# A change to a kernel

A Trainium2 kernel in raw Bass. Each change is traced through the code before it is run; then its result is given, and at the end why.

## The inputs

From the reference program:

~~~python
kernel_name = 'mk_recurrent_d2_jaxref_r8_dc5f8d'
~~~

The reference program's inputs, by name, type and shape:

~~~text
L0_attn_x: float32 [2, 1024, 128]
L0_attn_WQ: float32 [128, 128]
L0_attn_WK: float32 [128, 128]
L0_attn_WV: float32 [128, 128]
L0_attn_WO: float32 [128, 128]
L0_ffn_gate: float32 [128, 8]
L0_ffn_experts_w1: float32 [8, 128, 512]
L0_ffn_experts_w2: float32 [8, 512, 128]
L0_ffn_experts_w3: float32 [8, 128, 512]
L1_attn_W_omega: float32 [128, 128]
L1_attn_b_omega: float32 [128]
L1_attn_log_scale: float32 [128]
L1_attn_ln_gamma: float32 [512]
L1_attn_ln_beta: float32 [512]
L1_attn_W1: float32 [256, 512]
L1_attn_b1: float32 [256]
L1_attn_W2: float32 [128, 256]
L1_attn_b2: float32 [128]
L1_ffn_router_w: float32 [128, 8]
L1_ffn_w0_kernel: float32 [8, 128, 688]
L1_ffn_w1_kernel: float32 [8, 128, 688]
L1_ffn_wo_kernel: float32 [8, 688, 128]
~~~

## The kernel

This version passes the check below. Parts that the changes do not touch are left out, as marked.

~~~python
from contextlib import ExitStack
import numpy as np
import concourse.bass as bass
from concourse import mybir
ALU = mybir.AluOpType
ACT = mybir.ActivationFunctionType
F32 = mybir.dt.float32
BF16 = mybir.dt.bfloat16
I32 = mybir.dt.int32
I16 = mybir.dt.int16
AX_X = mybir.AxisListType.X
P = 128
B, S, D = 2, 1024, 128
T = B * S
NT = T // P
H, DK = 16, 8
HG = 4
NG = B * (H // HG)
QT = S // P
E = 8
# ... lines 21 to 26 left out
G1, C1 = 8, 64
SLOTS1 = E * G1 * C1
# ... lines 29 to 35 left out
BIG = 3.0e38
EPS = 1e-5
W_META, ID_META = D, D + 1
SCALE = float(DK) ** -0.5
# ... lines 40 to 48 left out
HALF_PI = float(np.float32(np.pi / 2))
# ... lines 50 to 73 left out
CHOICE_STEPS = 13
POSITION_STEPS = 22
SPREAD_BANK = (1, 3, 0, 2)
SCATTER_AT, SCATTER_EVERY = 3 * EXP_UNITS + 20, 3
# ... lines 78 to 84 stand in the diff
    steps, due = [], []
    def count(step):
        steps.append(step)
        for d in due:
# ... lines 89 to 101 left out
def routing_step(k, pair):
    turn, rest = divmod(EXP_UNITS * (k - 1) + pair, 2)
# ... lines 104 to 110 left out
def all_plans():
# ... lines 112 to 126 left out
    for k in range(NG + 1):
        plan = []
        pair = 0
        for r in range(NS):
            exps = exp_steps(r) if k < NG else []
            for i, step in enumerate(exps):
# ... lines 133 to 135 left out
                plan += routing_step(k, pair)
# ... lines 137 to 139 left out
                if k == 0 and pair % 4 == 3 and pair < 16:
                    plan.append(("logits", pair // 4))
                pair += 1
# ... lines 143 to 164 left out
def build(nc, x, WQ, WK, WV, WO, gate, w1, w2, w3, WomT, b_om, log_scale, gamma, beta, W1T, b1, W2T, b2,
# ... lines 166 to 174 left out
    with ExitStack() as ctx:
# ... lines 176 to 183 left out
        ones_d = sb("ones_d", [P, P])
# ... lines 185 to 194 left out
        rt = sb("rt", [P, 11, NT, E])
# ... lines 196 to 202 left out
        AW, MW = 101 * 256, 66 * 256
        arena = sb("arena", [P, AW + MW])
        def region(at, words, dt=F32):
            a = arena[:, at:at + words]
            return a if dt is F32 else a.bitcast(dt)
# ... lines 208 to 213 left out
        spread_w = region(23808, HG * KR, BF16).rearrange("p (w j r) -> p w j r", w=2, j=HG)
        V = region(20480, NT * H * 9).rearrange("p (n h d) -> p n h d", n=NT, h=H)
        OT = region(22784, 1024)
        mrow = region(23808, 1024, BF16).rearrange("p (s t) -> p s t", s=2)
# ... lines 218 to 225 stand in the diff
        wo_sb = region(AW + 16384, P)
        A2 = AW
        w1_sb = region(A2, 4096)
        w3_sb = region(A2 + 4096, 4096)
# ... lines 230 to 237 left out
        assert o + 1024 <= AW + MW
# ... lines 239 to 244 left out
        pscale = region(A2 + 2048, 1024)
# ... lines 246 to 248 left out
        W1g = region(12416, 1024).rearrange("p (c o) -> p c o", c=4)
# ... lines 250 to 256 left out
        XT1 = region(A2 + 12288, E * 512).rearrange("p (e g c) -> p e g c", e=E, g=G1)
        oh = region(18112, 8 * 512).rearrange("p (n c) -> p n c", n=8)
        iota = region(25280, 512)
        dest = region(25792, E * 4, I32)
        assert 25792 + E * 4 <= AW
        sums = shared[:, 0:1024].rearrange("p (a t) -> p a t", a=2)
        vecs = sb("vecs", [P, 16])
# ... lines 264 to 269 left out
        banks = ctx.enter_context(nc.psum_tensor("banks", [P, 8, 512], F32))
        psE = banks[:, 0:4, :].rearrange("p (s a) c -> p s (a c)", s=2)
        psM = banks[:, 4:6, :]
        psO = banks[:, 6:8, :].rearrange("p a c -> p (a c)")
# ... lines 274 to 277 left out
        names = """sum_ps sum_sb ld_const bc_done rows_in half_ready sqrt0_in sqrt0_out ld_spread stacked_done sel_ps sel_a sel_d ld_proj ld_moe0 ld_posr ld_L1 pads_in pads1_in xn_ready xT_ps xT_sb proj_ps
            p1_done rem_done v_ps v_sb ld_gate lg_ps lg_sb selb_ready pre_ps pre_sb routed
            m_ready m_free e_ready e_free pv_done o_evac turned mp_ready mrow_ready
            aT_ps aT_sb s_ps s_done rows_ready scattered blkpos_ready a_ps a_sb g_ps u_ps
            sg_done hid_done w1_now w3_now y_ps y_done f_done gated ew_free om_ps om_done
# ... lines 283 to 289 stand in the diff
        qk_store = [sem(f"qk_store{i}") for i in range(B)]
        slot_in = [sem(f"slot_in{i}") for i in range(3)]
        xb_in = [sem(f"xb_in{i}") for i in range(XB0)]
# ... lines 293 to 301 left out
            def link(ins):
                count[0] += 1
                ins.then_inc(Z[name], 1)
                eng.wait_ge(Z[name], count[0])
            return link
        def over_tiles(a):
            return a.unsqueeze(1).to_broadcast([P, NT, E])
        def over_experts(a):
            return a.unsqueeze(2).to_broadcast([P, NT, E])
        @block.sync
        def _(sp):
# ... lines 313 to 327 left out
            sp.wait_ge(Z["gate_zero"], 1)
# ... lines 329 to 367 left out
            def load_results():
# ... lines 369 to 372 left out
                    tiles = slice(8 * c, 8 * c + 8)
                    sp.dma_start(ya[:, tiles, :], ys[0][c * S:(c + 1) * S, :].rearrange("(n p) d -> p n d", p=P)).then_inc(ld_y[c], 16)
                    sp.dma_start(yb[:, tiles, :], ys[0][T + c * S:T + (c + 1) * S, :].rearrange("(n p) d -> p n d", p=P)).then_inc(ld_y[c], 16)
# ... lines 376 to 381 stand in the diff
                    sp.wait_ge(Z["rows_in"], 16 * 9)
                for half in range(2):
                    sp.wait_ge(Z["mrow_ready"], 2 * g + half + 1)
# ... lines 385 to 401 left out
                    sp.dma_start(dest1[0:SLOTS1, :].rearrange("(p j) o -> p (j o)", p=P), ids[:, 2 * NT:4 * NT]).then_inc(Z["pads1_in"], 16)
                elif g == 5:
                    sp.dma_start(ys[1][0:2 * T, :], pad_rows[0:2 * T, 0:D]).then_inc(Z["pads1_in"], 16)
# ... lines 405 to 415 stand in the diff
            sp.dma_start(iota, bass.AP(pos_rows.tensor, 2 * S, [[0, P], [1, 512]])).then_inc(Z["ld_L1"], 16)
            sp.dma_start(W2T_sb, W2T.rearrange("(c p) o -> p c o", p=P)).then_inc(Z["ld_L1"], 16)
            sp.dma_start(b2_sb, bass.AP(b2.tensor, 0, [[0, P], [1, D]])).then_inc(Z["ld_L1"], 16)
            def load_expert(e):
                s = e % 2
                if e >= 2:
                    sp.wait_ge(Z["g1_ps"], HT * (e - 1))
# ... lines 423 to 431 left out
            for e in range(E):
                load_expert(e)
                if e == 3:
                    sp.wait_ge(Z["scattered"], 16 * 4 * NT)
                    sp.dma_start(dest, dest1[0:SLOTS1, :].rearrange("(p j) o -> p (j o)", p=P)).then_inc(Z["dest_in"], 16)
# ... lines 437 to 447 left out
        def _(pool):
            pool.memset(V, 1.0).then_inc(Z["v_ones"], 1)
            pool.memset(mpart[:, :, :], -BIG).then_inc(Z["mem_set"], 1)
# ... lines 451 to 457 left out
            def scatter_destinations():
                for a in range(2):
                    pool.wait_ge(Z["routed"], 2 + a)
                    for n in range(NT):
                        if NT * a + n >= 4:
                            pool.wait_ge(Z["hid1_done"], (2 * (NT * a + n) - 4) // 3)
# ... lines 464 to 483 left out
            pool.wait_ge(Z["disp_ps"], G1)
            for s in range(2):
                ins = pool.memset(hT1[0:P - TW, s, 5, :], 0.0)
            ins.then_inc(Z["tail_zero"], 1)
            scatter_destinations()
            pool.wait_ge(Z["dest_in"], 16)
            for e in range(E):
                pool.wait_ge(Z["y1_done"], e + 1)
# ... lines 492 to 496 left out
        def _(act):
# ... lines 498 to 509 left out
            def across_copy(c):
                act.wait_ge(Z["xT_ps"], c + 1)
                act.copy(xnT[:, 512 * c:512 * c + 512], psM[:, 0, :]).then_inc(Z["xT_sb"], 1)
            across_copy(0)
            for c in range(4):
# ... lines 515 to 526 left out
                act.copy(V[:, 4 * c:4 * c + 4, :, 0:DK],
                         psM[:, 1, :].rearrange("p (n h d) -> p n h d", n=4, h=H)).then_inc(Z["v_sb"], 1)
# ... lines 529 to 533 left out
            act.activation(rs[:, 3, 0:2], rstd[:, 1, 0:2], ACT.Exp)
# ... lines 535 to 576 left out
            for k in range(NG + 1):
                for step in PLANS[k]:
                    if step[0] == "exp":
# ... lines 580 to 585 left out
                        act.activation(Pr[:, r % 4, heads[0]:heads[-1] + 1, 0:n],
                                       ring_e[e % 3][:, 0:len(heads) * n].rearrange("p (j c) -> p j c", j=len(heads)), ACT.Exp,
                                       scale=SCALE).then_inc(Z["e_free"], 1)
                        e += 1
                    elif step[0] == "counts":
                        act.wait_ge(Z["gates_d"], 1)
                        act.activation(rs[:, 3, :], rs[:, 2, :], ACT.Exp).then_inc(Z["gates_exp"], 1)
# ... lines 593 to 595 left out
                        if g >= 1:
                            act.wait_ge(Z["turned"], 2 * (g - 1) + half + 1)
                        act.copy(OT[:, 512 * half:512 * half + 512], O).then_inc(Z["o_evac"], 1)
                    elif step[0] == "experts0":
# ... lines 600 to 615 stand in the diff
                act.copy(xnT[:, 512 * c:512 * c + 512], psM[:, c % 2, :]).then_inc(Z["xT_sb"], 1)
            act.wait_ge(Z["gates_d"], 2)
            act.activation(rt[:, 1, :, :], rt[:, 1, :, :], ACT.Exp).then_inc(Z["gates_exp"], 1)
            for g in range(G1):
                act.wait_ge(Z["disp_ps"], g + 1)
                act.copy(XT1[:, :, g, :], psM[:, g % 2, :].rearrange("p (e c) -> p e c", e=E)).then_inc(Z["disp_sb"], 1)
            def gelu1(e, k):
                act.wait_ge(Z["g1_ps"], HT * e + k + 1)
                if not isinstance(e, int) or HT * e + k >= 2:
                    act.wait_ge(Z["hid1_done"], HT * e + k - 1)
                act.activation(act1[HP[k], k % 2, :], psE[0:HS[k][1], k % 2, 0:512],
                               ACT.Gelu_apprx_tanh).then_inc(Z["act1_done"], 1)
            for e in range(E):
                for k in range(HT):
                    gelu1(e, k)
                    if (e, k) == (2, 1):
                        act.wait_ge(Z["phi_ready"], 1)
                        act.activation(sinT, tmpB, ACT.Sin).then_inc(Z["sin_done"], 1)
                        act.activation(tmpA, tmpB, ACT.Abs).then_inc(Z["abs_ready"], 1)
                    elif (e, k) == (3, 1):
                        act.wait_ge(Z["abs_ready"], 1)
                        act.activation(cosT, tmpA, ACT.Sin, bias=vecs[:, 13:14], scale=-1.0).then_inc(Z["trig_done"], 1)
# ... lines 638 to 645 left out
                    elif (e, k) == (7, 1):
                        act.wait_ge(Z["sum_ps"], 1)
                        act.copy(sums[:, 0, :], psO[:, 0:512]).then_inc(Z["sum_sb"], 1)
            act.wait_ge(Z["sum_ps"], 2)
            act.copy(sums[:, 1, :], psO[:, 512:1024]).then_inc(Z["sum_sb"], 1)
            sqrt_of(3)
            for c in range(4):
                act.wait_ge(Z["rb_ps"], c + 1)
                act.copy(cosT[:, 512 * c:512 * c + 512], psO[:, 512 * (c % 2):512 * (c % 2) + 512]).then_inc(Z["rb_sb"], 1)
            for u in range(8):
                c, o = divmod(u, 2)
                act.wait_ge(Z["h1_pre"], u + 1)
                act.activation(h1g[:, o, 512 * c:512 * c + 512], h1g[:, o, 512 * c:512 * c + 512], ACT.Gelu,
                               bias=vecs[:, 14 + o:15 + o]).then_inc(Z["h1_act"], 1)
# ... lines 660 to 663 left out
        def _(dve):
            link = chain(dve, "dve_chain")
            def norm_moments(b):
# ... lines 667 to 673 left out
                dve.tensor_scalar(rstd[:, 0, tiles], mv[:, tiles, 1], EPS, None, ALU.add).then_inc(Z["sqrt_in"], 1)
            def norm_rows(b):
# ... lines 676 to 682 left out
                ins.then_inc(Z["xn1_ready"], 1)
            def root(var, times):
                dve.tensor_scalar(rstd[:, 0, :], var, EPS, None, ALU.add).then_inc(Z["sqrt_in"], 1)
                dve.wait_ge(Z["sqrt_out"], times)
                refine(slice(0, NT))
            def refine(tiles):
# ... lines 689 to 692 left out
                link(dve.tensor_scalar(t, t, -0.5, 1.5, ALU.mult, ALU.add))
# ... lines 694 to 703 left out
            R = [rt[:, i, :, :] for i in range(11)]
            r_ = [rs[:, i, :] for i in range(8)]
            tileS = [C[:, C_DUMP:C_DUMP + NT], C[:, C_DUMP + NT:C_DUMP + 2 * NT]]
            dve.memset(gate_sb[:, :, :], 0.0).then_inc(Z["gate_zero"], 1)
# ... lines 708 to 710 left out
            def moments(b):
# ... lines 712 to 719 left out
                dve.tensor_scalar(rstd[:, 0, tiles], mv[:, tiles, 1], EPS, None, ALU.add).then_inc(Z["sqrt0_in"], 1)
# ... lines 721 to 788 left out
            def choice0():
# ... lines 790 to 793 left out
                yield dve.tensor_tensor(sel_b[:, 0, :, :], R[2], R[3], ALU.add).then_inc(Z["selb_ready"], 1)
                yield dve.tensor_tensor(r_[2], r_[1], r_[0], ALU.subtract).then_inc(Z["gates_d"], 1)
            def positions0():
# ... lines 797 to 830 left out
                yield from picked_steps(r_[6], R[2], R[8])
                yield from picked_steps(r_[7], R[3], R[8])
                dve.tensor_copy(posn[:, 0, :], r_[6])
                yield dve.tensor_copy(posn[:, 1, :], r_[7]).then_inc(Z["routed"], 1)
                c40 = cmp[:, :].rearrange("p (j e) -> p j e", e=E)
                yield begin(dve.tensor_tensor(c40, C[:, C_BLK:C_BLK + NB0].unsqueeze(2).to_broadcast([P, NB0, E]),
                                              blk_f[:, 1, 0:E].unsqueeze(1).to_broadcast([P, NB0, E]), ALU.is_ge))
                after()
                yield begin(dve.tensor_reduce(blk_f[:, 3, :], c40, AX_X, ALU.add))
# ... lines 840 to 884 left out
            def combine(sem_, value, c):
                tiles = slice(8 * c, 8 * c + 8)
                dve.wait_ge(sem_, value)
                dve.tensor_tensor(ya[:, tiles, :], ya[:, tiles, :], yb[:, tiles, :], ALU.add).then_inc(Z["f_done"], 1)
            def finish(layer, c):
# ... lines 890 to 892 left out
                return dve.tensor_tensor(x1[:, tiles, :], x1[:, tiles, :], ya[:, tiles, :], ALU.add)
            choice, positions = choice0(), positions0()
            unit = 0
            dve.wait_ge(Z["mem_set"], 2)
            def unit_ready():
                dve.wait_ge(Z["m_ready"], unit + 1)
                return ring_m[unit % 4]
            for k in range(-1, NG + 1):
                for step in PLANS[k]:
                    if step[0] == "p1":
                        _, g, heads, i, half = step
                        n = min(512, (i + 1) * P - 512 * half)
                        ps = unit_ready()
                        part = mpart[:, :, :].rearrange("p (j i) h -> p j i h", j=HG)[:, heads[0]:heads[-1] + 1, i, half]
# ... lines 907 to 913 stand in the diff
                        ins.then_inc(Z["m_free"], 1)
                        unit += 1
                    elif step[0] == "logits":
                        c = step[1]
                        ps = unit_ready()
                        dve.tensor_copy(rt[:, 0, 4 * c:4 * c + 4, :], ps[:, 0:4 * E].rearrange("p (n e) -> p n e", e=E)).then_inc(Z["lg_sb"], 1)
                        dve.wait_ge(Z["lg_sb"], c + 1)
                        dve.sem_inc(Z["m_free"], 1)
                        unit += 1
# ... lines 923 to 926 left out
                    elif step[0] == "counts":
                        ps = unit_ready()
                        dve.tensor_copy(R[5], ps[:, 0:128].rearrange("p (n e) -> p n e", e=E))
                        dve.tensor_copy(R[6], ps[:, 256:384].rearrange("p (n e) -> p n e", e=E)).then_inc(Z["pre_sb"], 1)
                        dve.wait_ge(Z["pre_sb"], 1)
                        dve.sem_inc(Z["m_free"], 1)
                        unit += 1
                    elif step[0] == "negmax":
# ... lines 935 to 938 left out
                        dve.wait_ge(Z["m_free"], unit)
# ... lines 940 to 944 left out
                    elif step[0] == "maxrow":
                        _, g, half = step
                        ps = unit_ready()
                        if g >= 2:
                            dve.wait_ge(mrow_in[half], 64 * (g - 1))
                        dve.tensor_copy(mrow[:, g % 2, 512 * half:512 * half + 512], ps).then_inc(Z["mrow_ready"], 1)
                        dve.wait_ge(Z["mrow_ready"], 2 * g + half + 1)
                        dve.sem_inc(Z["m_free"], 1)
                        unit += 1
                    elif step[0] == "turn":
                        _, g, half = step
                        b, hq = divmod(g, H // HG)
                        ps = unit_ready().rearrange("p (n j c) -> p n j c", n=4, j=HG)
                        dve.wait_ge(Z["m_free"], unit)
                        link(dve.reciprocal(rc[:, :, :], ps[:, :, :, DK]))
                        n0 = QT * b + 4 * half
                        dve.tensor_tensor(attn[:, n0:n0 + 4, 32 * hq:32 * hq + 32].rearrange("p n (j d) -> p n j d", j=HG),
                                          ps[:, :, :, 0:DK], rc[:, :, :].unsqueeze(3).to_broadcast([P, 4, HG, DK]),
                                          ALU.mult).then_inc(Z["m_free"], 1)
                        unit += 1
# ... lines 965 to 968 left out
                    elif step[0] == "attn_turn":
                        c = step[1]
                        dve.tensor_copy(attnT0[:, 512 * c:512 * c + 512], unit_ready()).then_inc(Z["aT0_sb"], 1)
                        dve.wait_ge(Z["aT0_sb"], c + 1)
                        dve.sem_inc(Z["m_free"], 1)
                        unit += 1
                    elif step[0] == "attn_out":
                        c = step[1]
                        dve.tensor_copy(s_sb[:, 4 * c:4 * c + 4, :], unit_ready().rearrange("p (n d) -> p n d", d=D)).then_inc(Z["m_free"], 1)
                        unit += 1
                    elif step[0] == "finish":
                        if step[1] == 0:
                            dve.wait_ge(Z["m_free"], unit)
                            dve.wait_ge(Z["ld_posr"], 16)
                        link(finish(0, step[1]))
                    elif step[0] == "norm":
                        (norm_moments, norm_rows)[step[1]](0)
                    elif step[0] == "x_turn":
                        c = step[1]
                        dve.tensor_copy(xnT[:, 512 * c:512 * c + 512], unit_ready()).then_inc(Z["xT0_sb"], 1)
                        dve.wait_ge(Z["xT0_sb"], c + 1)
                        dve.sem_inc(Z["m_free"], 1)
                        unit += 1
                    elif step[0] == "logits1":
                        dve.tensor_copy(R[0][:, 0:QT, :], unit_ready()[:, 0:QT * E].rearrange("p (n e) -> p n e", e=E)).then_inc(Z["m_free"], 1)
                        unit += 1
            assert next(choice, None) is None and next(positions, None) is None
            dve.wait_ge(Z["s_done"], 2)
            for c in range(2, 4):
# ... lines 998 to 1011 stand in the diff
            link(dve.tensor_reduce(r_[0], R[0], AX_X, ALU.max))
            dve.tensor_tensor(R[1], R[0], over_experts(r_[0]), ALU.subtract).then_inc(Z["gates_d"], 1)
            dve.wait_ge(Z["gates_exp"], 2)
            link(dve.tensor_reduce(r_[0], R[1], AX_X, ALU.add))
            link(dve.reciprocal(r_[1], r_[0]))
            link(dve.tensor_tensor(R[0], R[1], over_experts(r_[1]), ALU.mult))
            first_max(R[0], r_[0], R[2], R[4], r_[4])
            link(dve.tensor_tensor(R[4], R[2], R[0], ALU.mult))
            link(dve.tensor_tensor(R[1], R[0], R[4], ALU.subtract))
            first_max(R[1], r_[1], R[3], R[4], r_[4])
            dve.tensor_copy(sel_b[:, 0, :, :], R[2])
            dve.tensor_copy(sel_b[:, 1, :, :], R[3]).then_inc(Z["selb_ready"], 1)
# ... lines 1024 to 1059 stand in the diff
                                         pscale[:, 512 * (c % 2):512 * (c % 2) + 512], ALU.add,
                                         ALU.mult).then_inc(Z["om_done"], 1)
            for a in range(2):
                link(dve.tensor_tensor(r_[4], r_[6 + a], r_[2 + a], ALU.subtract))
                link(dve.tensor_scalar(r_[5], r_[6 + a], 0.0, None, ALU.is_gt))
                link(dve.scalar_tensor_tensor(r_[2 + a], r_[2 + a], 32.0, C[:, C_GRP:C_GRP + NT], ALU.mult, ALU.add))
                link(dve.scalar_tensor_tensor(r_[2 + a], r_[4], 1.0 / 16.0, r_[2 + a], ALU.mult, ALU.add))
                link(dve.tensor_tensor(r_[2 + a], r_[2 + a], tileS[a], ALU.subtract))
                link(dve.tensor_tensor(r_[2 + a], r_[2 + a], r_[5], ALU.mult))
                link(dve.tensor_tensor(r_[2 + a], r_[2 + a], tileS[a], ALU.add))
                dve.tensor_copy(posn[:, a, :], r_[2 + a]).then_inc(Z["routed"], 1)
            def summed_half(c, t, b):
                cols = slice(S * b, S * b + S)
                link(dve.tensor_tensor_scan(t[:, cols], ones_f[:, 0:1].to_broadcast([P, S]), ctxT[:, c, cols], 0.0, ALU.mult, ALU.add))
            def averaged(t):
                tv = t.rearrange("p (b t) -> p b t", b=B)
                link(dve.tensor_tensor(tv, tv, rpos.unsqueeze(1).to_broadcast([P, B, S]), ALU.mult))
            def phase_half(b):
                cols = slice(S * b, S * b + S)
                dve.wait_ge(Z["om_done"], 4)
                link(dve.tensor_tensor_scan(tmpB[:, cols], ones_f[:, 0:1].to_broadcast([P, S]), tmpA[:, cols], 0.0, ALU.mult, ALU.add))
            def phase_less(w):
                link(dve.scalar_tensor_tensor(tmpB, tmpA, -w, tmpB, ALU.mult, ALU.add))
            def first_layer_centred():
                dve.wait_ge(Z["wg_ps"], 1)
                for c in range(4):
                    ins = dve.tensor_tensor(W1g[:, c, :], W1g[:, c, :], psO[:, 512:768], ALU.subtract)
                ins.then_inc(Z["wg_done"], 1)
            def recurrence(e, k):
# ... lines 1089 to 1092 left out
                elif (e, k) == (0, 5):
                    link(dve.tensor_scalar(tmpA, tmpB, 1.0 / TWO_PI, ROUND, ALU.mult, ALU.add))
# ... lines 1095 to 1103 left out
                elif (e, k) == (2, 3):
                    dve.wait_ge(Z["sin_done"], 1)
# ... lines 1106 to 1127 left out
                elif (e, k) == (5, 3):
                    dve.tensor_tensor(ctxT[:, 2, :], ctxT[:, 2, :], tmpB, ALU.add).then_inc(Z["ctx_ready"], 1)
                elif (e, k) == (5, 5):
                    dve.tensor_tensor(ctxT[:, 3, :], ctxT[:, 3, :], tmpA, ALU.subtract).then_inc(Z["ctx_ready"], 1)
                elif (e, k) == (6, 1):
                    link(dve.tensor_tensor(s_sb, xn, b2_sb.unsqueeze(1).to_broadcast([P, NT, D]), ALU.add))
# ... lines 1134 to 1145 left out
            def hidden1(s, e, k):
                dve.wait_ge(Z["act1_done"], HT * e + k + 1)
                if k < HT - 1:
                    dve.wait_ge(Z["u1_ps"], (HT - 1) * e + k + 1)
# ... lines 1150 to 1152 left out
                dve.tensor_tensor(hT1[HP[k], s, k, :], psE[HP[k], k % 2, at:at + 512], act1[HP[k], k % 2, :],
                                  ALU.mult).then_inc(Z["hid1_done"], 1)
            def result1(e):
# ... lines 1156 to 1158 left out
                dve.tensor_copy(yb1[:, e % 4, :, :], psM[:, e % 2, :].rearrange("p (m d) -> p m d", m=4)).then_inc(Z["y1_done"], 1)
# ... lines 1160 to 1173 left out
            def attended(c):
                dve.wait_ge(Z["h2_ps"], c + 1)
                tiles = slice(4 * c, 4 * c + 4)
                dve.tensor_tensor(s_sb[:, tiles, :], psM[:, c % 2, :].rearrange("p (n d) -> p n d", d=D),
                                  s_sb[:, tiles, :], ALU.add).then_inc(Z["s1_done"], 1)
# ... lines 1179 to 1200 left out
        def _(pe):
# ... lines 1202 to 1228 left out
            def counts(l, n, ps):
# ... lines 1230 to 1232 left out
                pe.matmul(ps[:, 256:256 + n], ones_b, chosen, start=True, stop=True).then_inc(Z["pre_ps"], 1)
# ... lines 1234 to 1299 left out
            unit = 0
            e = 0
            loaded = -1
            def unit_free():
                if unit >= 4:
                    pe.wait_ge(Z["m_free"], unit - 3)
                return ring_m[unit % 4]
            pe.wait_ge(Z["rows_in"], 16 * 9)
            for k in range(-1, NG + 1):
                for step in PLANS[k]:
# ... lines 1310 to 1325 left out
                    elif step[0] == "p1":
# ... lines 1327 to 1333 left out
                        ps = unit_free()
# ... lines 1335 to 1341 left out
                    elif step[0] == "logits":
                        pe.wait_ge(Z["ld_gate"], 32)
                        ps = unit_free()
# ... lines 1345 to 1349 left out
                    elif step[0] == "counts":
                        ps = unit_free()
# ... lines 1352 to 1355 left out
                    elif step[0] == "maxrow":
                        _, g, half = step
                        pe.wait_ge(Z["mp_ready"], 2 * g + half + 1)
                        ps = unit_free()
                        for i in range(4):
                            for j in range(HG):
                                ins = pe.matmul(ps[32 * j:32 * j + 32, P * i:P * i + P],
                                                MP[:, g % 2, j * QT + 4 * half + i, :], ident_b, start=True, stop=True)
                        ins.then_inc(Z["m_ready"], 1)
                        unit += 1
# ... lines 1366 to 1379 left out
                    elif step[0] == "turn":
                        _, g, half = step
                        pe.wait_ge(Z["o_evac"], 2 * g + half + 1)
                        ps = unit_free()
                        for n in range(4):
                            q = P * (4 * half + n)
                            ins = pe.transpose(ps[:, P * n:P * n + P], OT[:, q:q + P], ident)
# ... lines 1387 to 1389 left out
                        unit += 1
                    elif step[0] == "experts0":
                        pe.wait_ge(Z["e_free"], e)
                        pe.wait_ge(Z["m_free"], unit)
                        experts0()
                        pe.wait_ge(Z["y_done"], NB0)
                    elif step[0] == "attn_turn":
                        ps = unit_free()
                        for n in range(4):
                            ins = pe.transpose(ps[:, P * n:P * n + P], attn[:, 4 * step[1] + n, :], ident)
                        ins.then_inc(Z["m_ready"], 1)
                        unit += 1
                    elif step[0] == "attn_out":
                        c = step[1]
                        ps = unit_free()
                        pe.wait_ge(Z["aT0_sb"], c + 1)
                        for n in range(4):
                            q = P * (4 * c + n)
                            ins = pe.matmul(ps[:, P * n:P * n + P], attnT0[:, q:q + P], wo_sb, start=True, stop=True)
                        ins.then_inc(Z["m_ready"], 1)
                        unit += 1
                    elif step[0] == "x_turn":
                        ps = unit_free()
                        pe.wait_ge(Z["xn1_ready"], 1)
                        for n in range(4):
                            ins = across(4 * step[1] + n, ps[:, P * n:P * n + P])
                        ins.then_inc(Z["m_ready"], 1)
                        unit += 1
                    elif step[0] == "logits1":
                        ps = unit_free()
                        pe.wait_ge(Z["xT0_sb"], 2)
                        for n in range(QT):
                            ins = pe.matmul(ps[:, E * n:E * n + E], xnT[:, P * n:P * n + P], gate_sb[:, 1, 0:E], start=True, stop=True)
                        ins.then_inc(Z["m_ready"], 1)
                        unit += 1
            pe.wait_ge(Z["m_free"], unit)
            for c in range(2, 4):
                for n in range(4):
                    ins = pe.transpose(psM[:, c % 2, P * n:P * n + P], attn[:, 4 * c + n, :], ident)
                ins.then_inc(Z["aT_ps"], 1)
            for c in range(2, 4):
                pe.wait_ge(Z["aT_sb"], 2)
                for n in range(4):
# ... lines 1433 to 1443 stand in the diff
                for n in range(4):
                    ins = across(4 * c + n, psM[:, c % 2, P * n:P * n + P])
                ins.then_inc(Z["xT_ps"], 1)
            pe.wait_ge(Z["xT_sb"], 6)
            for n in range(QT, NT):
# ... lines 1449 to 1462 stand in the diff
                if g >= 2:
                    pe.wait_ge(Z["disp_sb"], g - 1)
# ... lines 1465 to 1470 stand in the diff
                if k == 0:
                    pe.wait_ge(w_in[s], 48 * uses)
                if e == 0 and k == 0:
                    pe.wait_ge(Z["disp_sb"], G1)
                if not isinstance(e, int) or HT * e + k >= 2:
                    pe.wait_ge(Z["act1_done"], HT * e + k - 1)
                if k == 1 and e:
                    pe.wait_ge(Z["hid1_done"], HT * e)
                if k == HT - 1:
                    pe.matmul(psE[:, k % 2, 0:512], up_tail[s], XT1[:, e, :, :], start=True, stop=True).then_inc(Z["g1_ps"], 1)
                    return
                pe.matmul(psE[0:hn, k % 2, 0:512], ew[s][0][:, h0:h0 + hn], XT1[:, e, :, :], start=True, stop=True).then_inc(Z["g1_ps"], 1)
                if not isinstance(e, int) or HT * e + k >= 2:
                    pe.wait_ge(Z["hid1_done"], HT * e + k - 1)
                pe.matmul(psE[0:hn, k % 2, 512:1024], ew[s][1][:, TW + h0:TW + h0 + hn], XT1[:, e, :, :], start=True, stop=True).then_inc(Z["u1_ps"], 1)
            def down1(s, e):
                pe.wait_ge(wo_in[s], 48 * (e // 2 + 1))
                pe.wait_ge(Z["hid1_done"], HT * (e + 1))
                if e >= 2:
                    pe.wait_ge(Z["y1_done"], e - 1)
                if e == 0:
                    pe.wait_ge(Z["tail_zero"], 1)
                for m in range(4):
                    for k in range(HT):
                        ins = pe.matmul(psM[:, e % 2, P * m:P * m + P], hT1[HD[k], s, k, P * m:P * m + P], ew[s][2][HD[k], k, :],
                                        start=(k == 0), stop=(k == HT - 1))
                ins.then_inc(Z["ew_free"], 1)
            def moments(a, src):
                pe.wait_ge(*((Z["ctx_ready"], 2) if a == 0 else (Z["sq_done"], 4)))
                for f in range(4):
                    for c in range(4):
                        ins = pe.matmul(psO[32 * c:32 * c + 32, 512 * a:512 * a + 512], ones_d[:, 0:32], src[f][:, 512 * c:512 * c + 512],
# ... lines 1503 to 1514 left out
            for a in range(2):
                pe.wait_ge(Z["sum_sb"], a + 1)
                for n in range(4):
                    ins = pe.transpose(psO[:, 512 * a + P * n:512 * a + P * n + P], sums[:, a, P * n:P * n + P], ident)
            ins.then_inc(Z["st_ps"], 1)
            def spread_scales():
                pe.wait_ge(Z["rb_diag"], 1)
                for c in range(4):
                    if c >= 2:
                        pe.wait_ge(Z["rb_sb"], c - 1)
                    pe.matmul(psO[:, 512 * (c % 2):512 * (c % 2) + 512], ones_f[:, :], sinT[:, 512 * c:512 * c + 512],
                              start=True, stop=True).then_inc(Z["rb_ps"], 1)
            def layer_1(u):
# ... lines 1528 to 1530 left out
                for f in range(4):
                    ins = pe.matmul(psE[:, u % 2, 0:512], W1g[:, f, P * o:P * o + P], ctxT[:, f, 512 * c:512 * c + 512],
                                    start=(f == 0), stop=(f == 3))
                ins.then_inc(Z["h1_ps"], 1)
            def layer_2(c):
# ... lines 1536 to 1538 left out
                for n in range(4):
                    q = P * (4 * c + n)
                    for o in range(2):
                        ins = pe.matmul(psM[:, c % 2, P * n:P * n + P], h1g[:, o, q:q + P], W2T_sb[:, o, :], start=(o == 0), stop=(o == 1))
                ins.then_inc(Z["h2_ps"], 1)
            for c in range(4):
                layer_1(2 * c)
                layer_1(2 * c + 1)
                if c == 0:
                    spread_scales()
                    pe.wait_ge(Z["y1_done"], E)
# ... lines 1550 to 1610 left out
~~~

## The check

Each version is built for the chip and then run in the instruction-level simulator with its race detector on. The run must end, and the outputs must be finite and agree with the reference within bounds. A version can fail by a data race, a semaphore race, a deadlock, NaN or inf, wrong values, a read of memory that it has not written, or a refusal by the build. The simulator fills memory that was never written with NaN and refuses most reads of bytes that still belong to an earlier tile.

## Change 1, to the kernel above

~~~diff
--- before.py
+++ after.py
@@ -78,7 +78,7 @@
 EXPERTS_AT = (6, 3)
 MIDDLE = {2: [("attn_turn", 0)], 4: [("attn_turn", 1)], 7: [("attn_out", 0)], 9: [("attn_out", 1)],
           16: [("combine", 0)], 19: [("combine", 1)], 21: [("gate", 0), ("gate", 1)], 25: [("finish", 0)], 26: [("finish", 1)],
-          28: [("norm", 0)], 32: [("norm", 1)], 36: [("x_turn", 0)], 38: [("x_turn", 1)], 41: [("logits1",)]}
+          28: [("norm", 0)], 33: [("root",)], 35: [("norm", 1)], 39: [("x_turn", 0)], 41: [("x_turn", 1)], 45: [("logits1",), ("scale",)]}
 MAX_TILES = ((3, 0, 2, 1), (7, 4, 6, 5))
 OPENING, LEAD, ROW_DELAY = 22, 40, 3
 def maxima_stream():
@@ -218,8 +218,7 @@
         MP = region(24832, 1024, BF16).rearrange("p (s m c) -> p s m c", s=2, m=32)
         x_in = region(AW + 12288, 2048).rearrange("p (n d) -> p n d", d=D)
         wqkv = region(AW + 14336, 512).rearrange("p (w d) -> p w d", w=4)
-        masked = region(AW + 14848, 1024, BF16).rearrange("p (s c) -> p s c", s=4)
-        tail_mask = region(AW + 15872, 512)
+        tail_mask = region(AW + 16512, 256, BF16)
         mpart = sb("mpart", [P, 32, 2])
         msm = sb("msm", [P, 4, 32])
         rc = sb("rc", [P, 4, HG])
@@ -283,7 +282,7 @@
             phi_ready abs_ready trig_done ctx_ready sq_done st_ps wprep cb_ps rb_diag rb_ps
             rb_sb h1_ps h1_pre h1_act h2_ps s1_done out_done dve_chain route_op gates_exp gates_d v_ones
             r_done p2_done mem_set zero_o x2_done wg_ps wg_done el_done sqrt_in sqrt_out
-            y1_done disp_ps disp_sb oh_ready dest_in sin_done u1_ps g1_ps hid1_done act1_done gate_zero tail_zero xn1_ready aT0_sb xT0_sb"""
+            y1_done disp_ps disp_sb oh_ready dest_in sin_done u1_ps g1_ps hid1_done act1_done gate_zero tail_zero xn1_ready aT0_sb xT0_sb ld_vecs"""
         Z = {n: sem(n) for n in names.split()}
         mrow_in = [sem(f"mrow_in{i}") for i in range(2)]
         ld_x = [sem(f"ld_x{i}") for i in range(2)]
@@ -376,6 +375,11 @@
                 sp.dma_start(x1, x_t).then_inc(Z["ld_posr"], 16)
             for g in range(NG):
                 if g == EXPERTS_AT[0] + 1:
+                    sp.dma_start(vecs[:, 0:1], b_om.rearrange("(p o) -> p o", o=1)).then_inc(Z["ld_vecs"], 16)
+                    sp.dma_start(vecs[:, 1:2], log_scale.rearrange("(p o) -> p o", o=1)).then_inc(Z["ld_vecs"], 16)
+                    sp.dma_start(vecs[:, 2:6], gamma.rearrange("(c p) -> p c", p=P), allow_slow_non_contiguous=True).then_inc(Z["ld_vecs"], 16)
+                    sp.dma_start(vecs[:, 6:10], beta.rearrange("(c p) -> p c", p=P), allow_slow_non_contiguous=True).then_inc(Z["ld_vecs"], 16)
+                    sp.dma_start(vecs[:, 10:12], b1.rearrange("(c p) -> p c", p=P), allow_slow_non_contiguous=True).then_inc(Z["ld_vecs"], 16)
                     first_blocks()
                     later_blocks()
                 if g == 0:
@@ -405,11 +409,6 @@
             sp.wait_ge(Z["pv_done"], NG * NS)
             sp.dma_start(WomT_sb, WomT).then_inc(Z["ld_L1"], 16)
             sp.dma_start(W1g, W1T.rearrange("(c p) o -> p c o", p=P)).then_inc(Z["ld_L1"], 16)
-            sp.dma_start(vecs[:, 0:1], b_om.rearrange("(p o) -> p o", o=1)).then_inc(Z["ld_L1"], 16)
-            sp.dma_start(vecs[:, 1:2], log_scale.rearrange("(p o) -> p o", o=1)).then_inc(Z["ld_L1"], 16)
-            sp.dma_start(vecs[:, 2:6], gamma.rearrange("(c p) -> p c", p=P), allow_slow_non_contiguous=True).then_inc(Z["ld_L1"], 16)
-            sp.dma_start(vecs[:, 6:10], beta.rearrange("(c p) -> p c", p=P), allow_slow_non_contiguous=True).then_inc(Z["ld_L1"], 16)
-            sp.dma_start(vecs[:, 10:12], b1.rearrange("(c p) -> p c", p=P), allow_slow_non_contiguous=True).then_inc(Z["ld_L1"], 16)
             sp.wait_ge(Z["f_done"], 2)
             sp.dma_start(pscale, bass.AP(pos_rows.tensor, 0, [[0, P], [1, S]])).then_inc(Z["ld_L1"], 16)
             sp.dma_start(rpos, bass.AP(pos_rows.tensor, S, [[0, P], [1, S]])).then_inc(Z["ld_L1"], 16)
@@ -600,16 +599,17 @@
                         experts0()
                     elif step[0] == "gate":
                         gate_half(0, step[1])
-                    elif step == ("norm", 0):
+                    elif step[0] == "root":
                         sqrt_of(1)
+                    elif step[0] == "scale":
+                        act.wait_ge(Z["ld_vecs"], 16 * 5)
+                        act.activation(vecs[:, 12:13], vecs[:, 1:2], ACT.Exp).then_inc(Z["el_done"], 1)
             for c in range(2, 4):
                 act.wait_ge(Z["aT_ps"], c - 1)
                 act.copy(attnT[:, 512 * c:512 * c + 512], psM[:, c % 2, :]).then_inc(Z["aT_sb"], 1)
             for c in range(2, 4):
                 act.wait_ge(Z["s_ps"], c - 1)
                 act.copy(s_sb[:, 4 * c:4 * c + 4, :], psM[:, c % 2, :].rearrange("p (n d) -> p n d", d=D)).then_inc(Z["s_done"], 1)
-            act.wait_ge(Z["ld_L1"], 16 * 12)
-            act.activation(vecs[:, 12:13], vecs[:, 1:2], ACT.Exp).then_inc(Z["el_done"], 1)
             sqrt_of(2)
             for c in range(2, 4):
                 act.wait_ge(Z["xT_ps"], 3 + c)
@@ -907,7 +907,7 @@
                         if len(heads) > 1:
                             ins = dve.tensor_reduce(part, ps[:, 0:len(heads) * n].rearrange("p (j c) -> p j c", j=len(heads)), AX_X, ALU.max)
                         elif i // 4 == half:
-                            ins = dve.tensor_tensor_reduce(masked[:, unit % 4, 0:n], ps[:, 0:n], tail_mask[:, 512 - n:512], 1.0, -BIG,
+                            ins = dve.tensor_tensor_reduce(ps[:, 0:n], ps[:, 0:n], tail_mask[:, 512 - n:512], 1.0, -BIG,
                                                            ALU.add, ALU.max, part)
                         else:
                             ins = dve.tensor_reduce(part, ps[:, 0:n], AX_X, ALU.max)
@@ -998,14 +998,6 @@
                 link(finish(0, c))
             norm_moments(1)
             norm_rows(1)
-            dve.wait_ge(Z["el_done"], 1)
-            dve.memset(vecs[:, 13:14], HALF_PI)
-            link(dve.tensor_scalar(pscale, pscale, vecs[:, 12:13], None, ALU.mult))
-            dve.wait_ge(Z["cb_ps"], 1)
-            link(dve.tensor_tensor(vecs[:, 14:16], psO[:, 0:2], vecs[:, 10:12], ALU.add))
-            for c in range(4):
-                ins = dve.tensor_scalar(W1g[:, c, :], W1g[:, c, :], vecs[:, 2 + c:3 + c], None, ALU.mult)
-            ins.then_inc(Z["wprep"], 1)
             dve.wait_ge(Z["lg_ps"], 1)
             dve.tensor_copy(R[0][:, QT:NT, :], psE[:, 0, 0:QT * E].rearrange("p (n e) -> p n e", e=E)).then_inc(Z["lg_sb"], 1)
             dve.wait_ge(Z["lg_sb"], 5)
@@ -1024,36 +1016,43 @@
             dve.wait_ge(Z["pre_ps"], 2)
             pre = [R[5], R[6]]
             tot = [R[7], R[8]]
-            for a in range(2):
-                dve.tensor_copy(pre[a], psM[:, 1, 128 * a:128 * a + 128].rearrange("p (n e) -> p n e", e=E))
-                ins = dve.tensor_copy(tot[a], psM[:, 1, 256 + 128 * a:384 + 128 * a].rearrange("p (n e) -> p n e", e=E))
-            ins.then_inc(Z["pre_sb"], 1)
+            dve.tensor_copy(rt[:, 5:9, :, :], psM[:, 1, :].rearrange("p (a n e) -> p a n e", a=4, e=E)).then_inc(Z["pre_sb"], 1)
             dve.wait_ge(Z["pre_sb"], 2)
             def pair(a):
                 return a.rearrange("p (g i) e -> p g i e", i=2)
             for a in range(2):
-                link(dve.tensor_tensor(pair(pre[a])[:, :, 1, :], pair(pre[a])[:, :, 1, :], pair(tot[a])[:, :, 0, :], ALU.add))
+                ins = dve.tensor_tensor(pair(pre[a])[:, :, 1, :], pair(pre[a])[:, :, 1, :], pair(tot[a])[:, :, 0, :], ALU.add)
             link(dve.tensor_tensor(pair(R[9])[:, :, 0, :], pair(tot[0])[:, :, 0, :], pair(tot[0])[:, :, 1, :], ALU.add))
             link(dve.tensor_scalar(pair(R[9])[:, :, 0, :], pair(R[9])[:, :, 0, :], float(C1), None, ALU.min))
+            link(dve.tensor_tensor(pair(pre[1]), pair(pre[1]),
+                                   pair(R[9])[:, :, 0, :].unsqueeze(2).to_broadcast([P, G1, 2, E]), ALU.add))
+            dve.scalar_tensor_tensor(R[4], pre[0], 1.0, R[2], ALU.add, ALU.mult)
+            link(dve.scalar_tensor_tensor(R[10], pre[1], 1.0, R[3], ALU.add, ALU.mult))
+            link(dve.tensor_tensor(R[4], R[4], R[10], ALU.add))
+            dve.wait_ge(Z["ld_L1"], 16 * 7)
+            for n in range(0, NT, 2):
+                if n >= 8:
+                    dve.wait_ge(Z["disp_ps"], n // 2 - 3)
+                dve.tensor_tensor(oh[:, n % 8:n % 8 + 2, :].rearrange("p i (e c) -> p i e c", e=E),
+                                  iota[:, 0:C1].unsqueeze(1).unsqueeze(1).to_broadcast([P, 2, E, C1]),
+                                  R[4][:, n:n + 2, :].unsqueeze(3).to_broadcast([P, 2, E, C1]), ALU.is_equal).then_inc(Z["oh_ready"], 1)
+            dve.wait_ge(Z["el_done"], 1)
+            dve.memset(vecs[:, 13:14], HALF_PI)
+            link(dve.tensor_scalar(pscale, pscale, vecs[:, 12:13], None, ALU.mult))
+            dve.wait_ge(Z["cb_ps"], 1)
+            link(dve.tensor_tensor(vecs[:, 14:16], psO[:, 0:2], vecs[:, 10:12], ALU.add))
+            for c in range(4):
+                ins = dve.tensor_scalar(W1g[:, c, :], W1g[:, c, :], vecs[:, 2 + c:3 + c], None, ALU.mult)
+            ins.then_inc(Z["wprep"], 1)
+            dve.wait_ge(Z["oh_ready"], G1)
             slots = C[:, C_SLOT:C_SLOT + NT * E].rearrange("p (n e) -> p n e", e=E)
             for a in range(2):
-                if a == 1:
-                    for i in range(2):
-                        link(dve.tensor_tensor(pair(pre[1])[:, :, i, :], pair(pre[1])[:, :, i, :], pair(R[9])[:, :, 0, :], ALU.add))
                 picked(r_[2 + a], R[2 + a], pre[a], R[4])
                 link(dve.tensor_tensor(R[10], pre[a], slots, ALU.add))
                 picked(r_[6 + a], R[2 + a], R[10], R[4])
                 link(dve.tensor_scalar(r_[5], r_[2 + a], float(C1), None, ALU.is_lt))
                 link(dve.tensor_tensor(r_[6 + a], r_[6 + a], r_[5], ALU.mult))
                 link(dve.tensor_tensor(rows[a][:, :, W_META], r_[a], r_[5], ALU.mult))
-            for n in range(0, NT, 2):
-                if n >= 8:
-                    dve.wait_ge(Z["disp_ps"], n // 2 - 3)
-                dve.tensor_scalar(oh[:, n % 8, :], iota, r_[6][:, n:n + 1], None, ALU.is_equal)
-                link(dve.tensor_scalar(oh[:, (n + 1) % 8, :], iota, r_[6][:, n + 1:n + 2], None, ALU.is_equal))
-                dve.scalar_tensor_tensor(oh[:, n % 8, :], iota, r_[7][:, n:n + 1], oh[:, n % 8, :], ALU.is_equal, ALU.add)
-                dve.scalar_tensor_tensor(oh[:, (n + 1) % 8, :], iota, r_[7][:, n + 1:n + 2], oh[:, (n + 1) % 8, :],
-                                         ALU.is_equal, ALU.add).then_inc(Z["oh_ready"], 1)
             for c in range(4):
                 dve.wait_ge(Z["om_ps"], c + 1)
                 dve.scalar_tensor_tensor(tmpA[:, 512 * c:512 * c + 512], psE[:, c // 2, 512 * (c % 2):512 * (c % 2) + 512], vecs[:, 0:1],
@@ -1433,11 +1432,6 @@
                     q = P * (4 * c + n)
                     ins = pe.matmul(psM[:, c % 2, P * n:P * n + P], attnT[:, q:q + P], wo_sb, start=True, stop=True)
                 ins.then_inc(Z["s_ps"], 1)
-            pe.wait_ge(Z["ld_L1"], 16 * 12)
-            for o in range(2):
-                for c in range(4):
-                    ins = pe.matmul(psO[:, o:o + 1], W1g[:, c, P * o:P * o + P], vecs[:, 6 + c:7 + c], start=(c == 0), stop=(c == 3))
-            ins.then_inc(Z["cb_ps"], 1)
             pe.wait_ge(Z["s_done"], 2)
             pe.wait_ge(Z["xn1_ready"], 2)
             for c in range(2, 4):
@@ -1449,14 +1443,15 @@
                 ins = pe.matmul(psE[:, 0, E * (n - QT):E * (n - QT) + E], xnT[:, P * n:P * n + P], gate_sb[:, 1, 0:E], start=True, stop=True)
             ins.then_inc(Z["lg_ps"], 1)
             counts(1, 256, psM[:, 1, :])
-            pe.wait_ge(Z["ld_L1"], 16 * 12)
+            pe.wait_ge(Z["ld_L1"], 16 * 7)
             for c in range(4):
                 pe.matmul(psE[:, c // 2, 512 * (c % 2):512 * (c % 2) + 512], WomT_sb, xnT[:, 512 * c:512 * c + 512],
                           start=True, stop=True).then_inc(Z["om_ps"], 1)
-            pe.wait_ge(Z["wprep"], 1)
-            for c in range(4):
-                ins = pe.matmul(psO[:, 512:768], ones_d[:, :], W1g[:, c, :], start=(c == 0), stop=(c == 3))
-            ins.then_inc(Z["wg_ps"], 1)
+            pe.wait_ge(Z["ld_L1"], 16 * 7)
+            for o in range(2):
+                for c in range(4):
+                    ins = pe.matmul(psO[:, o:o + 1], W1g[:, c, P * o:P * o + P], vecs[:, 6 + c:7 + c], start=(c == 0), stop=(c == 3))
+            ins.then_inc(Z["cb_ps"], 1)
             pe.wait_ge(Z["pre_sb"], 2)
             for g in range(G1):
                 pe.wait_ge(Z["oh_ready"], g + 1)
@@ -1465,6 +1460,10 @@
                 for i in range(2):
                     ins = pe.matmul(psM[:, g % 2, :], xn[:, 2 * g + i, :], oh[:, (2 * g + i) % 8, :], start=(i == 0), stop=(i == 1))
                 ins.then_inc(Z["disp_ps"], 1)
+            pe.wait_ge(Z["wprep"], 1)
+            for c in range(4):
+                ins = pe.matmul(psO[:, 512:768], ones_d[:, :], W1g[:, c, :], start=(c == 0), stop=(c == 3))
+            ins.then_inc(Z["wg_ps"], 1)
             pe.wait_ge(Z["om_done"], 4)
             def up1(s, e, k, uses):
                 h0, hn = HS[k]
~~~

### Trace

1. Hunks in order.
- `MIDDLE`: norm 1, x_turn and logits1 move later; new steps `root` (33) and `scale` (45).
- Regions: `masked` is gone; `tail_mask` becomes BF16, 256 words at AW+16512.
- New semaphore `ld_vecs`.
- SP: five `vecs` loads move to g == 7 and count on `ld_vecs`; they leave `ld_L1`.
- ACT: `sqrt_of(1)` runs at `root`; `el_done` Exp runs at `scale`.
- DVE p1: the masked reduce writes back into `ps`.
- DVE tail: el_done/cb_ps/wprep block moves behind the one-hots; one copy fills `rt[:, 5:9]`; `oh` is built from R[4].
- PE: `cb_ps` matmuls move after om, wg matmuls after dispatch; ld_L1 waits become 16 * 7.

2. Space. `wo_sb` is 128 words from AW+16384, ending at AW+16512. `tail_mask` holds 512 bf16 in 256 words, ending at AW+16768. MW = 66 * 256 = 16896, so 128 words (512 bytes) remain. `XT1` ends at A2+16384, below it. The lines that fill `tail_mask` and the region list before `assert o + 1024 <= AW + MW` are left out, so nothing is concluded from them.

3. In-place masked reduce. Is a PSUM output legal? `banks` is F32, and the Trainium skill's PSUM page allows VectorE writes of 4-byte dtypes and one PSUM tensor input; here the other input is `tail_mask` in SBUF. BIG = 3.0e38 is inside the bf16 range, and rounding it does not matter to a max. `ins.then_inc(Z["m_free"], 1)` rides on this very instruction, and `unit_free()` makes PE wait `unit - 3` before that bank is rewritten. Output and input are the same elements in step. Closed.

4. `ld_L1` count. Remaining increments: WomT, W1g, pscale, rpos, iota, W2T, b2, that is 7, so 112 = 16 * 7 is reachable and is the full count. Every printed wait for 16 * 12 is gone.

5. Who now orders the `vecs` loads before their readers? ACT waits `ld_vecs` 80 = 16 * 5, all five loads, then raises `el_done`. DVE waits `el_done` before reading columns 12, 10:12, 2:6, and column 0 later still. PE reads `vecs[:, 6 + c:7 + c]` for cb with only an `ld_L1` wait in front. Does another wait cover it? PE earlier executes `pe.wait_ge(Z["s_done"], 2)`. Both s_done increments come from ACT copies after the PLANS loop, thus after ACT met the `ld_vecs` wait in `scale`. The path DMA, ACT wait, s_done, PE is complete.

6. `scale` and deadlock. SP issues the loads at the head of g = 7, ahead of `first_blocks()`. `scale` at key 45 stands behind `combine` at 16 and 19, which needs expert results. ACT thus waits on something already needed to get there. The lines placing MIDDLE keys in the plans are left out; old key 41 shows they reach past 38 or so. The DVE and PE dispatch chains show no final else, so they ignore `root` and `scale`.

7. `root`. DVE `("norm", 0)` at 28 raises sqrt_in; ACT takes the root at 33; DVE norm_rows follows at 35; PE x_turn at 39 waits xn1_ready 1; logits1 at 45 waits xT0_sb 2, filled by the DVE at 39 and 41. The order is the same in every engine, with no cycle.

8. Combined copy. Columns 0:128, 128:256, 256:384, 384:512 go to R5, R6, R7, R8. The old code sent pre[a] from 128a and tot[a] from 256+128a, to the same places. `pre_sb` reaches 2 and the DVE waits for it.

9. Values of `oh`. pre is zero-based, as `is_lt` C1 tests it. The old code used `r_[6]` = 0 for a dropped token, with `is_gt` 0 as validity; so iota must not hold 0. The destination arithmetic (term over 16 plus C_GRP) fits slots of 64e+1 and iota 1..512; the tables are left out. R4 = (pre0+1)*R2 + (pre1+1)*R3: chosen expert gives position+1, others 0. Position 0 matches iota 1, column 0 of that expert; position 63 matches 64; position 64 gives 65 and matches none, hence dropped. R2 and R3 name different experts, so the sum never mixes. pre[1] has min(tot0, 64) added for both tiles of a pair through `unsqueeze(2)`, as the former i loop did, and only once.

10. Same-engine order. Two unlinked pre updates precede a linked R9 add; the linked wait covers the earlier ones, since VectorE is strict FIFO. R9, min, pre[1] and R10 are linked in turn; the unlinked R4 is covered by R10's link before the sum. `picked(..., R[4])` overwrites R4 only after `dve.wait_ge(Z["oh_ready"], G1)`.

11. Shapes and slots. `oh[:, n % 8:n % 8 + 2, :]` is [P,2,8,64], iota has steps 0,0,1, R4 steps 8,1,0: three free dims, like the attn multiply. n = 0 uses slots 0,1; n = 8 waits disp_ps 1 and reuses 0,1; n = 14 waits disp_ps 4 for slots 6,7, last read by g = 3. iota is covered by the new `ld_L1` wait.

12. Cycle test at the tail. PE: counts, om, cb, pre_sb, dispatch, wprep, wg, om_done. DVE: pre_sb, oh with disp_ps, el_done, cb_ps, wprep, picks, om_ps. cb precedes dispatch on PE, and wprep is raised with no need of wg. ACT evacuates disp_sb having passed gates_d 2. No cycle.

13. Hazards on W1g and psO. DVE scales W1g after cb_ps; wg reads it after wprep. cb uses bank 6, wg bank 7, so the DVE read of `psO[:, 0:2]` does not meet wg. The next writer of bank 6, moments, waits ctx_ready, raised later by the DVE.

14. Weighing. No fault was found in the printed lines. The riskiest access is PE's read of beta without its own `ld_vecs` wait, closed by `pe.wait_ge(Z["s_done"], 2)`. What remains open is the unseen use of AW+16512. The forecast is a pass.

Verdict before the run: it passes the check (chance of passing: 83 in 100).

### Result

The version passed the check.

## Why change 1 passed

A near version failed with a data race:

~~~text
RaceCondition: Single-core race (core 0)
READ(arena) without proper synchronization with prior op WRITE(arena) that updates ld_L1 to 80, but this READ only waited on ld_L1 >= 0. The prior op is SDMA packets on HWDGE queue of SP (qSPDynamicHW) engines 0,1,2,3,4,5,6,7,8,9,10,11,12,13,14,15 (#182 on engine 0).
Prior Instruction I-358 :  SP DMACopy out=[dt.float32@arena_set+25280:[[42752, 128], [1, 512]]] in=[dt.float32@in_pos_rows_dram_set+2048:[[0, 128], [1, 512]]] queue=qSPDynamicHW mode=Copy oob_is_err=True cce_op=AluOpType.bypass single_packet=False ant_dge_precooked=True  update:S[ld_L1]+=16
[cut]
~~~

From that version to this one:

~~~diff
--- before.py
+++ after.py
@@ -1030,4 +1030,5 @@
             link(dve.scalar_tensor_tensor(R[10], pre[1], 1.0, R[3], ALU.add, ALU.mult))
             link(dve.tensor_tensor(R[4], R[4], R[10], ALU.add))
+            dve.wait_ge(Z["ld_L1"], 16 * 7)
             for n in range(0, NT, 2):
                 if n >= 8:
~~~

The easiest place to break is the first read of `iota`. The rule, from the code and the message: a reader of DMA-written bytes must be ordered after the load has landed; a wait, its own or inherited, on the full count of the load's semaphore gives that. The Trainium skill's DMA page agrees that the data has landed only at the full count.

Before the change the one-hot lines stood behind `dve.wait_ge(Z["el_done"], 1)`, and ACT raised `el_done` only after `act.wait_ge(Z["ld_L1"], 16 * 12)`. So DVE inherited the `iota` load. Change 1 removes both: `el_done` now rests on `ld_vecs`, and its DVE wait stands after the one-hots. PE's own `ld_L1` wait comes after `counts(1, ...)`, so `pre_ps` does not carry it.

The added `dve.wait_ge(Z["ld_L1"], 16 * 7)` closes this: WomT, W1g, pscale, rpos, iota, W2T and b2 make 7 loads, 112.

The near version lacks just that line. Its message names I-358, the write at `arena` + 25280, which is `iota`, raising `ld_L1` to 80 (the fifth load), against a read that waited for 0. The reader is cut off; it is likely the one-hot `tensor_tensor` at n = 0, since n = 0, 2, 4, 6 carry no `disp_ps` wait, while later trips inherit PE's wait of 112.

The trace in hindsight. The forecast was right. Step 11's clause "iota is covered by the new `ld_L1` wait", with step 4's count of 7 loads, is what decided the case. Step 14 ranked the beta read as riskiest; that read is indeed closed by `s_done`, but the run shows `iota` as the access that one line decides, and the trace did not say which removed wait had covered it. Step 2 (who fills `tail_mask`), step 6 (where the MIDDLE keys fall) and step 9 (the table values) rested partly on left-out lines. In the simulator the pass settles the doubts over AW+16512, a cycle and the `iota` values; it settles nothing about a chip.

To carry over. When a change moves loads to another semaphore and moves a wait below its former followers, list every buffer those followers received through the old chain, and check that each first read has a wait, its own or inherited, on the full count of the load's semaphore.
